# A change to a kernel

A Trainium2 kernel in raw Bass. Each change is traced through the code before it is run; then its result is given, and at the end why.

## The inputs

From the reference program:

~~~python
kernel_name = 'mk_hybrid_d1_jaxref_r8_20dd0f'
~~~

The reference program's inputs, by name, type and shape:

~~~text
L0_attn_a_x: float32 [16, 256, 128]
L0_attn_a_Wq: float32 [128, 128]
L0_attn_a_bq: float32 [128]
L0_attn_a_Wk: float32 [128, 128]
L0_attn_a_bk: float32 [128]
L0_attn_a_Wv: float32 [128, 128]
L0_attn_a_bv: float32 [128]
L0_attn_a_Wo: float32 [128, 128]
L0_attn_a_bo: float32 [128]
L0_attn_b_c_attn_w: float32 [128, 384]
L0_attn_b_c_attn_b: float32 [384]
L0_attn_b_c_proj_w: float32 [128, 128]
L0_attn_b_c_proj_b: float32 [128]
L0_ffn_gate_w: float32 [64, 128]
L0_ffn_gate_bias: float32 [64]
L0_ffn_Wg: float32 [64, 88, 128]
L0_ffn_Wu: float32 [64, 88, 128]
L0_ffn_Wd: float32 [64, 128, 88]
L0_ffn_Sg: float32 [176, 128]
L0_ffn_Su: float32 [176, 128]
L0_ffn_Sd: float32 [128, 176]
~~~

## The kernel

This version passes the check below. Parts that the changes do not touch are left out, as marked.

~~~python
from contextlib import ExitStack
import numpy as np
import concourse.bass as bass
from concourse import mybir
F32 = mybir.dt.float32
F32R = mybir.dt.float32r
F16 = mybir.dt.float16
BF16 = mybir.dt.bfloat16
I32 = mybir.dt.int32
ACT = mybir.ActivationFunctionType
ALU = mybir.AluOpType
AX = mybir.AxisListType
P = 128
D = 128
BATCH, SEQ = 16, 256
TOKENS = BATCH * SEQ
TILE = 512
NTILES = TOKENS // TILE
NSUB = TILE // P
HEADS, HD = 16, 8
QUADS = HEADS // 4
EXPERTS, INNER = 64, 88
GROUPS, GSIZE, TOP_GROUPS = 8, 8, 4
ROUTED = EXPERTS * INNER
SHARED = 2 * INNER
SHARED_UNITS = 2
# ... lines 27 to 29 left out
SCALE = 1.0 / float(np.sqrt(HD))
NSUBS = TOKENS // P
PAIRS = NSUBS // 2
U32 = mybir.dt.uint32
RUN = 4
CHUNKS = ((0, 112), (112, 96), (208, 96))
LOCAL = 304
LOCAL_PAD = 320
TILE_RUNS = 32
MTILES = 368
MGROUPS = MTILES // 4
DUMP = MTILES * TILE_RUNS
SPARE = LOCAL - P * 8 // RUN
# ... lines 43 to 48 stand in the diff
def moe_constants(pool, g, made, iota):
    steps = [0]
    def then(ins):
# ... lines 52 to 54 left out
    def quadrant(t, a, b):
        return t[a * EXPERTS:(a + 1) * EXPERTS, b * EXPERTS:(b + 1) * EXPERTS]
    for t in (g.earlier, g.same_expert, g.first_half, g.same_half):
        then(pool.memset(t[:], 0.0))
    for h in range(2):
        t = quadrant(g.earlier, h, h)
        then(pool.memset(t, 1.0))
        then(pool.affine_select(out=t, in_=t, compare_op=ALU.is_gt, fill=0.0, base=0, pattern=[[1, EXPERTS]],
# ... lines 63 to 85 left out
def layernorm(nc, g, tag, logits, constants=False):
    with ExitStack() as ctx:
        def sb(n, s, d=F32): return ctx.enter_context(nc.sbuf_tensor(f"{tag}_{n}", s, d))
        sem = g.sems(tag)
        xc = sb("xc", [P, 3, TILE])
        sq, diag, xn = (sb(n, [P, 2, TILE]) for n in ("sq", "diag", "xn"))
        sd, rstd = sb("sd", [P, 2, NSUB]), sb("rstd", [P, 2, NSUB])
        iota = sb("iota", [P, MTILES], I32) if constants else None
        mean, var, spread = [g.bank[0], g.bank[1]], g.bank[2][:, 0:NSUB], g.bank[3]
        mean_ready, centred, squared, var_ready, sd_ready, inverted, diag_ready, spread_ready, normed = (
            sem(n) for n in ("mean_ready", "centred", "squared", "var_ready", "sd_ready", "inverted", "diag_ready",
                             "spread_ready", "normed"))
        if logits:
            hi_ready, lo_ready, logits_ready = (sem(n) for n in ("hi_ready", "lo_ready", "logits_ready"))
        else:
            stored = [sem(f"stored{u}") for u in range(2)]
            made = sem("made")
# ... lines 103 to 135 left out
        def _(dve):
            for n in range(NTILES + 3):
                if n < NTILES:
# ... lines 139 to 142 left out
                    dve.tensor_tensor(xc[:, n % 3, :], g.x_res[:, n * TILE:(n + 1) * TILE], mean[n % 2],
                                      ALU.subtract).then_inc(centred, 1)
                if 1 <= n <= NTILES:
                    m = n - 1
                    dve.wait_ge(sd_ready, m + 1)
                    dve.reciprocal(rstd[:, m % 2, :], sd[:, m % 2, :]).then_inc(inverted, 1)
# ... lines 149 to 155 left out
                if 2 <= n <= NTILES + 1:
# ... lines 157 to 159 left out
                    if m >= 2:
# ... lines 161 to 164 left out
                        else:
                            dve.wait_ge(stored[m % 2], 16 * (m // 2))
                    dve.tensor_tensor(xn[:, m % 2, :], xc[:, m % 3, :], spread, ALU.mult).then_inc(normed, 1)
                if logits and n >= 3:
                    m = n - 3
                    at = slice(m * TILE, (m + 1) * TILE)
                    dve.wait_ge(hi_ready, m + 1)
                    dve.wait_ge(normed, m + 1)
                    dve.scalar_tensor_tensor(g.xl[:, at], xn[:, m % 2, :], XS, g.xh[:, at], ALU.mult,
                                             ALU.subtract).then_inc(lo_ready, 1)
        @block.scalar
        def _(act):
            for n in range(NTILES + 2):
# ... lines 178 to 188 left out
                if logits and n >= 2:
                    m = n - 2
                    act.wait_ge(normed, m + 1)
                    act.activation(g.xh[:, m * TILE:(m + 1) * TILE], xn[:, m % 2, :], ACT.Copy,
                                   scale=XS).then_inc(hi_ready, 1)
# ... lines 194 to 205 left out
def routing(nc, g, tag):
    with ExitStack() as ctx:
        def sb(n, s, d=F32): return ctx.enter_context(nc.sbuf_tensor(f"{tag}_{n}", s, d))
        sem = g.sems(tag)
# ... lines 210 to 224 left out
        (runs, before, ends, start4, both, upto, base, delta, block64) = (
            sb(n, [P, PAIRS]) for n in ("runs", "before", "ends", "start4", "both", "upto", "base", "delta", "block64"))
# ... lines 227 to 244 left out
        ps_passed = g.bank[3][0:1, 0:MTILES]
# ... lines 246 to 248 left out
        def _(act):
# ... lines 250 to 252 left out
            for k in range(8):
                act.wait_ge(turned, k + 1)
                act.activation(g.xw[:, 4 * k:4 * k + 4, :].rearrange("p b c -> p (b c)"), g.bank[k % 4].bitcast(F16),
                               ACT.Copy).then_inc(copied, 1)
            for h, dst in enumerate((g.w_hi, g.w_lo)):
                for u in range(2):
                    act.wait_ge(wT_ready, 2 * h + u + 1)
                    act.activation(dst[:, 8 * u:8 * u + 8, :].rearrange("p q t -> p (q t)"),
                                   g.bank[(6 + u, u)[h]].bitcast(F16), ACT.Copy).then_inc(wT_copied, 1)
        @block.vector
        def _(dve):
# ... lines 264 to 268 left out
            def rounded(out, src):
                link(dve.tensor_scalar(out, src, ROUND, None, ALU.add))
                link(dve.tensor_scalar(out, out, ROUND, None, ALU.subtract))
# ... lines 272 to 293 left out
            own = gs.unsqueeze(3).to_broadcast([P, NSUBS, GROUPS, GROUPS])
# ... lines 295 to 323 left out
            dve.tensor_scalar(runs[:], runs[:], ROUND, None, ALU.subtract).then_inc(runs_ready, 1)
# ... lines 325 to 338 left out
            dve.tensor_scalar(tiles[:], tiles[:], ROUND, None, ALU.subtract).then_inc(tiles_ready, 1)
            link(dve.tensor_tensor(base[:], upto[:], both[:], ALU.subtract))
            link(dve.tensor_tensor(base[:], ps_first, base[:], ALU.add))
            dve.tensor_tensor(base[:], base[:], before[:], ALU.subtract).then_inc(placed, 1)
# ... lines 343 to 345 left out
            dve.tensor_tensor(lo, work[:], hi, ALU.subtract).then_inc(halves_ready, 1)
# ... lines 347 to 349 left out
            link(dve.tensor_scalar(tile0[:], ps_tile0, float(TILE_RUNS), None, ALU.mult))
            link(dve.tensor_tensor(tile1[:], ps_tile0, tiles[:], ALU.add))
            dve.tensor_scalar(passed[:], g.ramp[0:EXPERTS, :], tile1[0:EXPERTS, 0:1], None, ALU.is_ge).then_inc(passed_ready, 1)
            link(dve.tensor_scalar(delta[:], base[:], tile0[:, 0:1], None, ALU.add))
            link(dve.tensor_scalar(block64[:], delta[:], 1.0 / 64, None, ALU.mult))
            rounded(block64[:], block64[:])
# ... lines 356 to 362 left out
                                             ALU.is_lt, ALU.mult)
            i.then_inc(owner_ready, 1)
            dve.wait_ge(nthT_ready, 1)
# ... lines 366 to 373 stand in the diff
                link(dve.tensor_copy(found[R, :, h, :, :], ps_found[h].rearrange("p (q c two) -> p q c two", c=3, two=2)))
            pair = found[R].rearrange("p q h c two -> p (q h c) two")
            link(dve.scalar_tensor_tensor(where[R].rearrange("p b c -> p (b c)"), pair[:, :, 0], 64.0, pair[:, :, 1], ALU.mult, ALU.add))
            lr = g.local_run[R].unsqueeze(1).to_broadcast([112, NSUBS, 3])
# ... lines 378 to 381 left out
            link(dve.tensor_tensor(over[R], g.local_run[R, 2:3].to_broadcast([112, NSUBS]), flat, ALU.is_ge))
# ... lines 383 to 385 left out
        def _(pe):
            for k in range(8):
                if k >= 4:
                    pe.wait_ge(copied, k - 3)
                out = g.bank[k % 4].bitcast(F16)
                for b in range(4):
                    at = slice((4 * k + b) * P, (4 * k + b + 1) * P)
# ... lines 393 to 397 left out
            pe.wait_ge(copied, 8)
# ... lines 399 to 408 left out
            for h in range(2):
                half = slice(h * EXPERTS, (h + 1) * EXPERTS)
# ... lines 411 to 427 left out
            pe.matmul(ps_passed, g.ones16[0:EXPERTS, 0:1], passed[:], start=True, stop=True).then_inc(passed_sum, 1)
# ... lines 429 to 431 left out
            for b in range(NSUBS):
                half = slice((b % 2) * EXPERTS, (b % 2 + 1) * EXPERTS)
# ... lines 434 to 438 left out
def dispatch(nc, g, tag):
    with ExitStack() as ctx:
        def sb(n, s, d=F32): return ctx.enter_context(nc.sbuf_tensor(f"{tag}_{n}", s, d))
        sem = g.sems(tag)
# ... lines 443 to 446 left out
        hh = [sb(f"hh{k}", [INNER, TILE], F16) for k in range(2)]
        hl = [sb(f"hl{k}", [INNER, TILE], F16) for k in range(2)]
        (offsets_ready, pick_ready, rows_ready, sent_act, sent_dve, gate_up, silu_done, h_ready, hh_ready, hl_ready,
         down_done, added, nth4_ready) = (sem(n) for n in (
             "offsets_ready", "pick_ready", "rows_ready", "sent_act", "sent_dve", "gate_up", "silu_done", "h_ready",
             "hh_ready", "hl_ready", "down_done", "added", "nth4_ready"))
        written = [sem(f"written{k}") for k in range(6)]
        ps_z = g.bank[0][:, 0:LOCAL]
        ps_rows = [g.psum[:, 512:1536], g.psum[:, 1536:2560]]
        ps_gate, ps_up, ps_down = g.bank[5], g.bank[6], g.bank[7]
        units = SHARED_UNITS * NTILES
        K = 3 * NSUBS
# ... lines 459 to 465 left out
        def _(pe):
            def offsets(b):
                half = slice((b % 2) * EXPERTS, (b % 2 + 1) * EXPERTS)
                if b >= 1:
# ... lines 470 to 475 stand in the diff
                if b + 1 < NSUBS:
                    offsets(b + 1)
                for c, (off, n) in enumerate(CHUNKS):
# ... lines 479 to 481 left out
                    for j in range(RUN):
                        m = pe.matmul(ps_rows[k % 2][0:n, j * 2 * D:(j + 1) * 2 * D], pick[:, b % 2, j, off:off + n],
# ... lines 484 to 491 stand in the diff
                            pe.wait_ge(free, u)
                        w_hi, w_lo = g.sgu[:, c, a:a + INNER], g.sgu[:, c, a + INNER:a + 2 * INNER]
                        pe.matmul(ps[0:INNER, :], w_hi, g.xh[:, x], start=True, stop=False)
# ... lines 495 to 511 stand in the diff
                    n = CHUNKS[c][1]
                    act.wait_ge(rows_ready, k + 1)
                    if k >= 6:
# ... lines 515 to 530 stand in the diff
                i = dve.memset(nth4[:, j:j + 1], float(j))
            i.then_inc(nth4_ready, 1)
            dve.wait_ge(nth4_ready, 1)
            def add(v):
# ... lines 535 to 546 stand in the diff
                dve.wait_ge(rows_ready, k + 1)
# ... lines 548 to 566 stand in the diff
            for b in range(NSUBS):
                for c, (off, n) in enumerate(CHUNKS):
                    k = 3 * b + c
                    wait_sent(pool, k)
                    pool.indirect_dma_start(
                        out=g.x_table, out_offset=bass.IndirectOffsetOnAxis(ap=g.row[0:n, b, c:c + 1].bitcast(U32), axis=0),
# ... lines 573 to 575 left out
def experts(nc, g, tag):
    with ExitStack() as ctx:
        def sb(n, s, d=F32): return ctx.enter_context(nc.sbuf_tensor(f"{tag}_{n}", s, d))
        sem = g.sems(tag)
        xg = [sb(f"xg{k}", [P, RUN * 2 * D], F16) for k in range(4)]
        xT = [sb(f"xT{k}", [P, 2, RUN, P], F16) for k in range(3)]
# ... lines 582 to 592 stand in the diff
        block = ctx.enter_context(nc.Block())
        @block.sync
        def _(sp):
            def load(s):
# ... lines 597 to 605 stand in the diff
                if s + 4 < G:
                    sp.wait_ge(turned, s + 1)
                    load(s + 4)
                if s >= 4:
                    store(s - 4)
            for s in range(G - 4, G):
                store(s)
            for k in range(4):
# ... lines 614 to 631 stand in the diff
                    if s >= 2:
                        pe.wait_ge(xT_ready, s - 1)
                    out = ps_T[s % 2].bitcast(F16)
                    for half in range(2):
                        for j in range(RUN):
                            k = half * RUN + j
                            m = pe.transpose(out[:, k * P:(k + 1) * P], xg[s % 4][:, (2 * j + half) * D:(2 * j + half + 1) * D],
                                             g.ident16[:])
# ... lines 640 to 670 stand in the diff
            for s in range(G + 2):
                if s < G:
                    act.wait_ge(turned, s + 1)
                    if s >= 3:
                        act.wait_ge(up_done, s - 2)
                    act.activation(xT[s % 3][:].rearrange("p h j r -> p (h j r)"), ps_T[s % 2].bitcast(F16),
                                   ACT.Copy).then_inc(xT_ready, 1)
                if 1 <= s <= G:
                    m = s - 1
                    act.wait_ge(gate_done, m + 1)
                    if m >= 3:
                        act.wait_ge(hl_ready, m - 2)
                    act.activation(h[m % 3][:], ps_gate[m % 2][0:INNER, :], ACT.Silu, scale=1.0 / (XS * WS)).then_inc(silu_done, 1)
                if s >= 2:
                    m = s - 2
                    act.wait_ge(h_ready, m + 1)
                    if m >= 3:
                        act.wait_ge(down_done, m - 2)
                    act.activation(hh[m % 3][:], h[m % 3][:], ACT.Copy).then_inc(hh_ready, 1)
        @block.vector
        def _(dve):
            for s in range(G + 4):
                if 1 <= s <= G:
                    m = s - 1
                    dve.wait_ge(up_done, m + 1)
                    dve.wait_ge(silu_done, m + 1)
                    dve.scalar_tensor_tensor(h[m % 3][:], ps_up[m % 2][0:INNER, :], HS / (XS * WS), h[m % 3][:], ALU.mult,
                                             ALU.mult).then_inc(h_ready, 1)
                if s >= 4:
                    m = s - 4
# ... lines 701 to 707 stand in the diff
                pool.wait_ge(hh_ready, m + 1)
                pool.wait_ge(h_ready, m + 1)
                if m >= 3:
                    pool.wait_ge(down_done, m - 2)
                pool.tensor_tensor(hl[m % 3][:], h[m % 3][:], hh[m % 3][:], ALU.subtract).then_inc(hl_ready, 1)
def combine(nc, g, tag, out_dram):
    with ExitStack() as ctx:
        def sb(n, s, d=F32): return ctx.enter_context(nc.sbuf_tensor(f"{tag}_{n}", s, d))
# ... lines 716 to 725 stand in the diff
        block = ctx.enter_context(nc.Block())
        @block.gpsimd
        def _(pool):
            for b in range(NSUBS):
                for c, (off, n) in enumerate(CHUNKS):
# ... lines 731 to 737 stand in the diff
        def _(pe):
            def offsets(b):
                half = slice((b % 2) * EXPERTS, (b % 2 + 1) * EXPERTS)
                if b >= 2:
                    pe.wait_ge(back_ready, b - 1)
                    pe.wait_ge(copied, b - 1)
                for c, (off, n) in enumerate(CHUNKS):
                    own = g.owner[half, b // 2, off:off + M]
                    out = ps_z[b % 2][0:M, c * P:(c + 1) * P]
                    pe.matmul(out, own, g.place[half, b // 2, :], start=True, stop=False)
                    m = pe.matmul(out, g.minus4[half, off:off + M], g.ones16[half, :], start=False, stop=True)
# ... lines 749 to 757 stand in the diff
                if b + 1 < NSUBS:
                    offsets(b + 1)
                pe.wait_ge(back_ready, b + 1)
                if b >= 2:
# ... lines 762 to 771 stand in the diff
            for b in range(NSUBS):
# ... lines 773 to 794 stand in the diff
            add(NSUBS - 1)
        if out_dram is not None:
            @block.sync
            def _(sp):
                for n in range(NTILES):
                    at = slice(n * TILE, (n + 1) * TILE)
                    sp.wait_ge(added, NSUB * (n + 1))
                    sp.dma_start(out_dram[:, at], g.x_res[:, at]).then_inc(stored, 16)
                sp.wait_ge(stored, 16 * NTILES)
def flow_attention(nc, g, ins, tag):
    with ExitStack() as ctx:
        def sb(n, s, d=F32): return ctx.enter_context(nc.sbuf_tensor(f"{tag}_{n}", s, d))
        sem = g.sems(tag)
        xa = sb("xa", [P, TILE])
# ... lines 809 to 828 left out
        (x_loaded, qkv_ready, qk_ready, v_copied, cum_ready, dots_ready, flow_ready, fcum_ready, cons_ready, cs_ready,
         alloc_ready, ccum_ready, vs_ready, qs_ready, kv_ready, kvcum_ready, mixed, o_ready, oT_ready, oT_copied,
         proj_ready, added, chain) = (sem(n) for n in (
# ... lines 832 to 841 left out
        zero = sb("zero", [P, RUN * 2 * D], F16)
        w_loaded, w_scaled, w_hi, w_lo, s_loaded, s_scaled, s_hi, zeroed, cleared = (
            sem(n) for n in ("w_loaded", "w_scaled", "w_hi", "w_lo", "s_loaded", "s_scaled", "s_hi", "zeroed", "cleared"))
# ... lines 845 to 848 left out
        def cols(s):
            t, b = s // 2, s % 2
            return slice(b * SEQ + t * P, b * SEQ + (t + 1) * P)
        @block.sync
        def _(sp):
            sp.dma_start(s_stage[:, 0, :], ins["wg"][:, ROUTED:]).then_inc(s_loaded, 16)
            sp.dma_start(s_stage[:, 1, :], ins["wu"][:, ROUTED:]).then_inc(s_loaded, 16)
            sp.dma_start(sd_stage[:], ins["wd"][ROUTED:, :].rearrange("(e p) d -> p e d", p=INNER)).then_inc(s_loaded, 16)
            with sp.Fori(0, NTILES) as i:
                sp.wait_ge(qkv_ready, 1 + i)
                sp.dma_start(xa[:], g.xn_dram[:, bass.ds(i * TILE, TILE)]).then_inc(x_loaded, 16)
                sp.wait_ge(w_lo, 1 + 3 * i)
                sp.dma_start(w_stage[0][:], ins["wg"][:, bass.ds(i * COLS, COLS)]).then_inc(w_loaded, 16)
                sp.dma_start(w_stage[1][:], ins["wu"][:, bass.ds(i * COLS, COLS)]).then_inc(w_loaded, 16)
                sp.dma_start(d_stage[:], ins["wd"][bass.ds(i * COLS, COLS), :].rearrange("(e p) d -> p e d", p=INNER)).then_inc(w_loaded, 16)
                sp.wait_ge(cleared, 1)
                for k in range(ZERO_PER):
# ... lines 866 to 872 stand in the diff
            pe.sem_inc(qkv_ready, 1)
            def running(out, src):
                pe.matmul(out[0], g.tri[:], src[0], start=True, stop=True)
                pe.matmul(out[1], g.tri[:], src[1], start=True, stop=False)
                return pe.matmul(out[1], g.ones[:], src[0], start=False, stop=True)
            with pe.Fori(0, NTILES) as i:
                pe.wait_ge(x_loaded, 16 * i + 16)
                for s in range(4):
                    x = xa[:, cols(s)]
# ... lines 882 to 892 left out
                pe.wait_ge(added, 1 + i)
                running([ps_cs[:, 0:32], ps_cs[:, 32:64]], [cs[:, 2 * t:2 * t + 2, :] for t in range(2)]).then_inc(ccum_ready, 1)
                for s in range(4):
# ... lines 896 to 899 left out
                    for c in range(2):
                        at = slice(c * 512, (c + 1) * 512)
# ... lines 902 to 914 left out
        def _(act):
            act.wait_ge(s_loaded, 48)
            act.activation(s_stage[:], s_stage[:], ACT.Copy, scale=WS)
            act.activation(sd_stage[:], sd_stage[:], ACT.Copy, scale=WS).then_inc(s_scaled, 1)
# ... lines 919 to 921 left out
            act.activation(g.sd[:, :, 0:D], sd_stage[:], ACT.Copy).then_inc(s_hi, 1)
            with act.Fori(0, NTILES) as i:
                act.wait_ge(qkv_ready, 1 + i + 1)
                act.activation(qk[:].rearrange("p s d -> p (s d)"), ps_qk, ACT.Sigmoid).then_inc(qk_ready, 1)
                act.activation(v[:].rearrange("p s d -> p (s d)"), ps_v, ACT.Copy).then_inc(v_copied, 1)
# ... lines 927 to 932 left out
                act.activation(d_stage[:], d_stage[:], ACT.Copy, scale=WS).then_inc(w_scaled, 1)
# ... lines 934 to 937 left out
                act.activation(g.wd[:, bass.ds(i * PER, PER), 0:D], d_stage[:], ACT.Copy).then_inc(w_hi, 1)
                act.wait_ge(oT_ready, i + 1)
                act.activation(oT[:], ps_oT, ACT.Copy).then_inc(oT_copied, 1)
        @block.vector
        def _(dve):
            dve.sem_inc(added, 1)
# ... lines 944 to 1023 left out
def softmax_attention(nc, g, tag):
    with ExitStack() as ctx:
        def sb(n, s, d=F32): return ctx.enter_context(nc.sbuf_tensor(f"{tag}_{n}", s, d))
        sem = g.sems(tag)
# ... lines 1028 to 1070 left out
        def _(pe):
            pe.sem_inc(v_raw, 1)
            with pe.Fori(0, NTILES) as i:
# ... lines 1074 to 1080 left out
                for s in range(4):
                    at = g.bank[7][:, s * P:(s + 1) * P]
# ... lines 1083 to 1085 left out
                for b in range(2):
                    pe.wait_ge(st_ready, NST * i + NST)
                    for q in range(QUADS):
# ... lines 1089 to 1097 left out
                        rows = slice(32 * q, 32 * q + 32)
# ... lines 1099 to 1114 left out
                for u in range(2 * QUADS + 1):
                    if u < 2 * QUADS:
# ... lines 1117 to 1125 left out
                        rows = slice(32 * q, 32 * q + 32)
# ... lines 1127 to 1185 left out
        def _(dve):
            dve.sem_inc(added, 1)
            with dve.Fori(0, NTILES) as i:
# ... lines 1189 to 1193 left out
                for n in range(NST):
                    dve.wait_ge(st_signed, i * NST + n + 1)
                    low = g.split[:, 1:2] if n < QUADS else g.split[:, 3:4]
# ... lines 1197 to 1199 left out
                for b in range(2):
# ... lines 1201 to 1210 left out
                    dve.tensor_tensor(maxrows[:, b, :, :, 25], negmax[:, b, :, :], maxrows[:, b, :, :, 24],
                                      ALU.subtract).then_inc(mrow_ready, 1)
# ... lines 1213 to 1220 left out
                for b in range(2):
                    for q in range(4):
                        dve.wait_ge(av_ready, (2 * i + b) * QUADS + q + 1)
                        dve.tensor_copy(avT[:, q, :], g.bank[6 + q % 2][:, 0:SEQ]).then_inc(av_copied, 1)
# ... lines 1225 to 1236 left out
                dve.scalar_tensor_tensor(x, g.bank[7], g.bo_b[:, 0:1], x, ALU.add, ALU.add).then_inc(added, 1)
                assert steps[0] == NLINKS, steps
def setup(nc, g, ins, tag, first):
    with ExitStack() as ctx:
        sem = g.sems(tag)
        loaded, made, inverted = sem("loaded"), sem("made"), sem("inverted")
# ... lines 1243 to 1246 left out
        def _(sp):
# ... lines 1248 to 1256 left out
            for dst, src in pairs:
                sp.dma_start(dst, src).then_inc(loaded, 16)
            sp.wait_ge(loaded, 16 * len(pairs))
# ... lines 1260 to 1297 left out
def build(nc, ins, outT):
    with ExitStack() as ctx:
# ... lines 1300 to 1302 left out
        def sems(tag):
            def sem(n):
                g.held.append(nc.alloc_semaphore(name=f"{tag}_{n}"))
                return g.held[-1]
            return sem
        g.sems = sems
        def sb(n, s, d=F32): return ctx.enter_context(nc.sbuf_tensor(n, s, d))
        g.psum = ctx.enter_context(nc.psum_tensor("psum", [P, 8 * 512], F32))
        g.bank = [g.psum[:, k * 512:(k + 1) * 512] for k in range(8)]
        g.x_res = sb("x_res", [P, TOKENS])
        g.gate_wT, g.gate_bias, g.lower8 = sb("gate_wT", [P, EXPERTS]), sb("gate_bias", [P, EXPERTS]), sb("lower8", [P, 64])
        g.wo_b, g.bo_b = sb("wo_b", [P, D]), sb("bo_b", [P, 1])
        g.ones, g.ones_d, g.ident, g.ident16, g.ln_eps = sb("ones", [P, P]), sb("ones_d", [P, P]), sb("ident", [P, P]), sb("ident16", [P, P], F16), sb("ln_eps", [P, 1])
        g.earlier, g.same_expert, g.first_half, g.same_half = (sb(n, [P, P]) for n in ("earlier", "same_expert", "first_half", "same_half"))
# ... lines 1317 to 1327 stand in the diff
            g.wq_b, g.wk_b = sc("wq_b", [P, QUADS, P]), sc("wk_b", [P, QUADS, P])
            g.bq_b, g.bk_b, g.split = sc("bq_b", [P, QUADS]), sc("bk_b", [P, QUADS]), sc("split", [P, 4])
            g.wv_b, g.bv_b = sc("wv_b", [P, D]), sc("bv_b", [1, D])
# ... lines 1331 to 1333 left out
        def moe(tag, out_dram):
            with ExitStack() as c3:
                def sk(n, s, d=F32): return c3.enter_context(nc.sbuf_tensor(f"{tag}_{n}", s, d))
                g.xh, g.xl = sk("xh", [P, TOKENS], F16), sk("xl", [P, TOKENS], F16)
                g.scores = sk("scores", [P, NSUBS * EXPERTS])
                weights = g.scores[:].bitcast(F16)
                g.w_hi = weights[:, 0:PAIRS * P].rearrange("p (q t) -> p q t", t=P)
                g.w_lo = weights[:, PAIRS * P:].rearrange("p (q t) -> p q t", t=P)
                g.xw = sk("xw", [P, NSUBS, 2 * D], F16)
# ... lines 1343 to 1349 stand in the diff
                experts(nc, g, f"{tag}_exp")
                combine(nc, g, f"{tag}_sum", out_dram)
            nc.all_engine_barrier()
# ... lines 1353 to 1413 left out
~~~

## The check

Each version is built for the chip and then run in the instruction-level simulator with its race detector on. The run must end, and the outputs must be finite and agree with the reference within bounds. A version can fail by a data race, a semaphore race, a deadlock, NaN or inf, wrong values, a read of memory that it has not written, or a refusal by the build. The simulator fills memory that was never written with NaN and refuses most reads of bytes that still belong to an earlier tile.

## Change 1, to the kernel above

~~~diff
--- before.py
+++ after.py
@@ -43,6 +43,8 @@
 RUN_ROWS = DUMP + 13 * P
 XS, WS, HS, TS = 64.0, 16.0, 16.0, 64.0
 GUW = 4 * INNER
+EW = GUW + 2 * D
+YS = 16.0
 ROUND = 12582912.0
 class Shared:
     pass
@@ -366,8 +368,7 @@
             turned_nth = g.psum[:, 2048:3072].bitcast(F16).rearrange("p (q t) -> p q t", t=P)
             dve.tensor_tensor(g.place[:], turned_nth, start4[:].unsqueeze(2).to_broadcast([P, PAIRS, P]), ALU.add)
             dve.wait_ge(passed_sum, 1)
-            dve.tensor_scalar(g.expert[:, 0, :], ps_passed, float(EXPERTS - 1), float(GUW), ALU.min, ALU.mult)
-            dve.tensor_scalar(g.expert[:, 1, :], ps_passed, float(EXPERTS - 1), float(2 * D), ALU.min, ALU.mult)
+            dve.tensor_scalar(g.expert[:], ps_passed, float(EXPERTS - 1), float(EW), ALU.min, ALU.mult)
             R = slice(0, 112)
             dve.wait_ge(found_ready, 1)
             for h in range(2):
@@ -470,6 +471,16 @@
                     pe.wait_ge(pick_ready, b)
                 pe.matmul(ps_z, g.place[half, b // 2, :], g.owner[half, b // 2, 0:LOCAL], start=True, stop=False)
                 pe.matmul(ps_z, g.ones16[half, :], g.minus4[half, 0:LOCAL], start=False, stop=True).then_inc(offsets_ready, 1)
+            def down(u):
+                c = u % SHARED_UNITS
+                pe.wait_ge(hl_ready, u + 1)
+                pe.wait_ge(hh_ready, u + 1)
+                if c == 0 and u >= 2:
+                    pe.wait_ge(added, u // SHARED_UNITS)
+                w_hi, w_lo = g.sd[:, c, 0:D], g.sd[:, c, D:2 * D]
+                pe.matmul(ps_down, w_hi, hh[u % 2][:], start=(c == 0), stop=False)
+                pe.matmul(ps_down, w_hi, hl[u % 2][:], start=False, stop=False)
+                pe.matmul(ps_down, w_lo, hh[u % 2][:], start=False, stop=(c == SHARED_UNITS - 1)).then_inc(down_done, 1)
             offsets(0)
             for b in range(NSUBS):
                 pe.wait_ge(pick_ready, b + 1)
@@ -484,8 +495,8 @@
                                       g.xw[:, b, :], start=True, stop=True)
                     m.then_inc(rows_ready, 1)
                 u, odd = divmod(b, 2)
-                c = u % SHARED_UNITS
                 if not odd:
+                    c = u % SHARED_UNITS
                     x = slice(u // SHARED_UNITS * TILE, (u // SHARED_UNITS + 1) * TILE)
                     for ps, a, free in ((ps_gate, 0, silu_done), (ps_up, 2 * INNER, h_ready)):
                         if u >= 1:
@@ -495,17 +506,16 @@
                         pe.matmul(ps[0:INNER, :], w_hi, g.xl[:, x], start=False, stop=False)
                         m = pe.matmul(ps[0:INNER, :], w_lo, g.xh[:, x], start=False, stop=True)
                     m.then_inc(gate_up, 1)
-                else:
-                    pe.wait_ge(hl_ready, u + 1)
-                    pe.wait_ge(hh_ready, u + 1)
-                    if c == 0 and u >= 2:
-                        pe.wait_ge(added, u // SHARED_UNITS)
-                    w_hi, w_lo = g.sd[:, c, 0:D], g.sd[:, c, D:2 * D]
-                    pe.matmul(ps_down, w_hi, hh[u % 2][:], start=(c == 0), stop=False)
-                    pe.matmul(ps_down, w_hi, hl[u % 2][:], start=False, stop=False)
-                    pe.matmul(ps_down, w_lo, hh[u % 2][:], start=False, stop=(c == SHARED_UNITS - 1)).then_inc(down_done, 1)
+                elif u >= 1:
+                    down(u - 1)
+            down(units - 1)
         @block.scalar
         def _(act):
+            def rounded(u):
+                act.wait_ge(h_ready, u + 1)
+                if u >= 2:
+                    act.wait_ge(down_done, u - 1)
+                act.activation(hh[u % 2][:], h[u % 2][:], ACT.Copy).then_inc(hh_ready, 1)
             for b in range(NSUBS):
                 for c in range(2):
                     k = 3 * b + c
@@ -515,16 +525,14 @@
                         act.wait_ge(written[k % 6], 16 * (k // 6))
                     act.activation(sent[0:n, k % 6, :], ps_rows[k % 2][0:n, :], ACT.Copy).then_inc(sent_act, 1)
                 u, odd = divmod(b, 2)
-                if not odd:
+                if odd:
                     act.wait_ge(gate_up, u + 1)
                     if u >= 2:
                         act.wait_ge(hl_ready, u - 1)
                     act.activation(h[u % 2][:], ps_gate[0:INNER, :], ACT.Silu, scale=1.0 / (XS * WS)).then_inc(silu_done, 1)
-                else:
-                    act.wait_ge(h_ready, u + 1)
-                    if u >= 2:
-                        act.wait_ge(down_done, u - 1)
-                    act.activation(hh[u % 2][:], h[u % 2][:], ACT.Copy).then_inc(hh_ready, 1)
+                elif u >= 1:
+                    rounded(u - 1)
+            rounded(units - 1)
         @block.vector
         def _(dve):
             for j in range(RUN):
@@ -535,12 +543,27 @@
                 dve.wait_ge(down_done, SHARED_UNITS * (v + 1))
                 x = g.x_res[:, v * TILE:(v + 1) * TILE]
                 dve.scalar_tensor_tensor(x, ps_down, 1.0 / (WS * HS), x, ALU.mult, ALU.add).then_inc(added, 1)
-            for b in range(NSUBS):
+            def choose(b):
                 dve.wait_ge(offsets_ready, b + 1)
                 if b >= 2:
                     dve.wait_ge(rows_ready, 3 * (b - 1))
                 dve.tensor_tensor(pick[:, b % 2, :, :], ps_z.unsqueeze(1).to_broadcast([P, RUN, LOCAL]),
                                   nth4[:].unsqueeze(2).to_broadcast([P, RUN, LOCAL]), ALU.is_equal).then_inc(pick_ready, 1)
+            def gated(u):
+                dve.wait_ge(gate_up, u + 1)
+                dve.wait_ge(silu_done, u + 1)
+                dve.scalar_tensor_tensor(h[u % 2][:], ps_up[0:INNER, :], HS / (XS * WS), h[u % 2][:], ALU.mult,
+                                         ALU.mult).then_inc(h_ready, 1)
+            def low(u):
+                dve.wait_ge(hh_ready, u + 1)
+                dve.wait_ge(h_ready, u + 1)
+                if u >= 2:
+                    dve.wait_ge(down_done, u - 1)
+                dve.tensor_tensor(hl[u % 2][:], h[u % 2][:], hh[u % 2][:], ALU.subtract).then_inc(hl_ready, 1)
+            choose(0)
+            for b in range(NSUBS):
+                if b + 1 < NSUBS:
+                    choose(b + 1)
                 u, odd = divmod(b, 2)
                 k = 3 * b + 2
                 n = CHUNKS[2][1]
@@ -548,19 +571,13 @@
                 if k >= 6:
                     dve.wait_ge(written[k % 6], 16 * (k // 6))
                 dve.tensor_copy(sent[0:n, k % 6, :], ps_rows[k % 2][0:n, :]).then_inc(sent_dve, 1)
-                if not odd:
-                    dve.wait_ge(gate_up, u + 1)
-                    dve.wait_ge(silu_done, u + 1)
-                    dve.scalar_tensor_tensor(h[u % 2][:], ps_up[0:INNER, :], HS / (XS * WS), h[u % 2][:], ALU.mult,
-                                             ALU.mult).then_inc(h_ready, 1)
-                else:
-                    if u >= 2 and u % SHARED_UNITS == 0:
+                if odd:
+                    gated(u)
+                elif u >= 1:
+                    low(u - 1)
+                    if u >= 3 and u % SHARED_UNITS == 1:
                         add(u // SHARED_UNITS - 1)
-                    dve.wait_ge(hh_ready, u + 1)
-                    dve.wait_ge(h_ready, u + 1)
-                    if u >= 2:
-                        dve.wait_ge(down_done, u - 1)
-                    dve.tensor_tensor(hl[u % 2][:], h[u % 2][:], hh[u % 2][:], ALU.subtract).then_inc(hl_ready, 1)
+            low(units - 1)
             add(units // SHARED_UNITS - 1)
         @block.gpsimd
         def _(pool):
@@ -582,11 +599,12 @@
         h = [sb(f"h{k}", [INNER, TILE]) for k in range(3)]
         hh = [sb(f"hh{k}", [INNER, TILE], F16) for k in range(3)]
         hl = [sb(f"hl{k}", [INNER, TILE], F16) for k in range(3)]
-        y = [sb(f"y{k}", [P, 4, D]) for k in range(4)]
+        y = [sb(f"y{k}", [P, 4, 2, D], F16) for k in range(4)]
         ps_T, ps_gate, ps_up, ps_out = ([g.bank[2 * k], g.bank[2 * k + 1]] for k in range(4))
         (turned, xT_ready, gate_done, up_done, silu_done, h_ready, hh_ready, hl_ready, down_done, y_ready) = (
             sem(n) for n in ("turned", "xT_ready", "gate_done", "up_done", "silu_done", "h_ready", "hh_ready",
                              "hl_ready", "down_done", "y_ready"))
+        yh_ready = sem("yh_ready")
         loaded = [sem(f"loaded{k}") for k in range(4)]
         stored = [sem(f"stored{k}") for k in range(4)]
         G = MGROUPS
@@ -597,9 +615,9 @@
                 sp.dma_start(xg[s % 4][:], g.x_table[s * P:(s + 1) * P, :]).then_inc(loaded[s % 4], 16)
             def store(s):
                 sp.wait_ge(y_ready, s + 1)
-                rows = g.y_table[s * P:(s + 1) * P, :].rearrange("(i r) (j d) -> j r i d", r=TILE_RUNS, d=D)
+                rows = g.y_table[s * P:(s + 1) * P, :].rearrange("(i r) (j d) -> j r i d", r=TILE_RUNS, d=2 * D)
                 for j in range(RUN):
-                    sp.dma_start(rows[j], y[s % 4][j * TILE_RUNS:(j + 1) * TILE_RUNS, :, :]).then_inc(stored[s % 4], 16)
+                    sp.dma_start(rows[j], y[s % 4][j * TILE_RUNS:(j + 1) * TILE_RUNS, :, :, :].rearrange("r i h d -> r i (h d)")).then_inc(stored[s % 4], 16)
             for s in range(4):
                 load(s)
             for s in range(G):
@@ -614,18 +632,14 @@
                 sp.wait_ge(stored[k], 16 * RUN * (G // 4))
         @block.tensor
         def _(pe):
-            gu_at, wd_at = [None] * G, [None] * G
-            def starts(kind, m, width):
-                return nc.values_load_multi_w_load_instructions(
-                    g.expert[0:1, kind, 4 * m:4 * m + 4], engines=[mybir.EngineType.PE], min_val=0,
-                    max_val=(EXPERTS - 1) * width,
-                    skip_runtime_bounds_check_because="the table holds min(count, EXPERTS - 1) times this width")[1]
+            at = [None] * G
+            we = g.we[:].rearrange("p e c -> p (e c)")
+            def part(rows, start, a, n):
+                return we[0:rows, a:(EXPERTS - 1) * EW + a + n][:, bass.ds(start, n)]
             def three(out, a_hi, a_lo, b_hi, b_lo):
                 pe.matmul(out, a_hi, b_hi, start=True, stop=False)
                 pe.matmul(out, a_hi, b_lo, start=False, stop=False)
                 return pe.matmul(out, a_lo, b_hi, start=False, stop=True)
-            gu = g.gu[:].rearrange("p e c -> p (e c)")
-            wd = g.wd[:].rearrange("p e c -> p (e c)")
             for s in range(G + 3):
                 if s < G:
                     pe.wait_ge(loaded[s % 4], 16 * (s // 4 + 1))
@@ -640,31 +654,37 @@
                     m.then_inc(turned, 1)
                 if 1 <= s <= G:
                     m_ = s - 1
-                    gu_at[m_] = starts(0, m_, GUW)
-                    wd_at[m_] = starts(1, m_, 2 * D)
+                    _, at[m_] = nc.values_load_multi_w_load_instructions(
+                        g.expert[0:1, 4 * m_:4 * m_ + 4], engines=[mybir.EngineType.PE], min_val=0, max_val=(EXPERTS - 1) * EW,
+                        skip_runtime_bounds_check_because="the table holds min(count, EXPERTS - 1) times EW")
+                    w = [[part(P, at[m_][i], k * INNER, INNER) for k in range(4)] for i in range(4)]
+                    for i in range(4):
+                        for k in range(4):
+                            pe.lower_ap(w[i][k], for_matmul_weights=True)
                     pe.wait_ge(xT_ready, m_ + 1)
-                    for ps, a, free, done in ((ps_gate, 0, silu_done, gate_done), (ps_up, 2 * INNER, h_ready, up_done)):
+                    for ps, k, free, done in ((ps_gate, 0, silu_done, gate_done), (ps_up, 2, h_ready, up_done)):
                         if m_ >= 2:
                             pe.wait_ge(free, m_ - 1)
                         for i in range(4):
-                            e = gu_at[m_][i]
                             x = xT[m_ % 3][:, :, :, i * TILE_RUNS:(i + 1) * TILE_RUNS]
-                            m = three(ps[m_ % 2][0:INNER, i * P:(i + 1) * P], gu[:, bass.ds(e + a, INNER)],
-                                      gu[:, bass.ds(e + a + INNER, INNER)], x[:, 0], x[:, 1])
+                            m = three(ps[m_ % 2][0:INNER, i * P:(i + 1) * P], w[i][k], w[i][k + 1], x[:, 0], x[:, 1])
                         m.then_inc(done, 1)
                 if s >= 3:
                     m_ = s - 3
+                    w = [[part(INNER, at[m_][i], GUW + k * D, D) for k in range(2)] for i in range(4)]
+                    for i in range(4):
+                        for k in range(2):
+                            pe.lower_ap(w[i][k])
                     pe.wait_ge(hh_ready, m_ + 1)
                     pe.wait_ge(hl_ready, m_ + 1)
                     if m_ >= 2:
                         pe.wait_ge(y_ready, m_ - 1)
                     for i in range(4):
-                        e = wd_at[m_][i]
                         c = slice(i * P, (i + 1) * P)
                         out = ps_out[m_ % 2][:, c]
-                        pe.matmul(out, hh[m_ % 3][:, c], wd[:, bass.ds(e, D)], start=True, stop=False)
-                        pe.matmul(out, hl[m_ % 3][:, c], wd[:, bass.ds(e, D)], start=False, stop=False)
-                        m = pe.matmul(out, hh[m_ % 3][:, c], wd[:, bass.ds(e + D, D)], start=False, stop=True)
+                        pe.matmul(out, hh[m_ % 3][:, c], w[i][0], start=True, stop=False)
+                        pe.matmul(out, hl[m_ % 3][:, c], w[i][0], start=False, stop=False)
+                        m = pe.matmul(out, hh[m_ % 3][:, c], w[i][1], start=False, stop=True)
                     m.then_inc(down_done, 1)
         @block.scalar
         def _(act):
@@ -701,7 +721,11 @@
                     dve.wait_ge(down_done, m + 1)
                     if m >= 4:
                         dve.wait_ge(stored[m % 4], 16 * RUN * (m // 4))
-                    dve.tensor_copy(y[m % 4][:].rearrange("p i d -> p (i d)"), ps_out[m % 2]).then_inc(y_ready, 1)
+                    out = ps_out[m % 2].rearrange("p (i d) -> p i d", d=D)
+                    dve.tensor_scalar(y[m % 4][:, :, 0, :], out, YS / (WS * HS), None, ALU.mult).then_inc(yh_ready, 1)
+                    dve.wait_ge(yh_ready, m + 1)
+                    dve.scalar_tensor_tensor(y[m % 4][:, :, 1, :], out, YS / (WS * HS), y[m % 4][:, :, 0, :], ALU.mult,
+                                             ALU.subtract).then_inc(y_ready, 1)
         @block.gpsimd
         def _(pool):
             for m in range(G):
@@ -716,10 +740,11 @@
         sem = g.sems(tag)
         W = 3 * P
         M = CHUNKS[0][1]
-        rows = sb("rows", [P, 2, 3, RUN * D])
-        weight = sb("weight", [P, 2, W])
-        back = sb("back", [P, 2, RUN, W])
-        ps_z, ps_w, ps_out = ([g.bank[2 * k], g.bank[2 * k + 1]] for k in range(3))
+        rows = sb("rows", [P, 2, 3, RUN, 2, D], F16)
+        weight = sb("weight", [P, 2, 2, W], F16)
+        back = sb("back", [P, 2, RUN, 2, W], F16)
+        ps_z, ps_out = [g.bank[0], g.bank[1]], [g.bank[6], g.bank[7]]
+        ps_w = [g.psum[:, 1024:2048], g.psum[:, 2048:3072]]
         offsets_ready, weight_ready, copied, back_ready, summed, added, stored = (
             sem(n) for n in ("offsets_ready", "weight_ready", "copied", "back_ready", "summed", "added", "stored"))
         read = [sem(f"read{k}") for k in range(6)]
@@ -731,7 +756,7 @@
                     if b >= 2 and c == 0:
                         pool.wait_ge(summed, b - 1)
                     pool.indirect_dma_start(
-                        out=rows[0:n, b % 2, c, :], out_offset=None, in_=g.y_table,
+                        out=rows[0:n, b % 2, c, :, :, :].rearrange("p j h d -> p (j h d)"), out_offset=None, in_=g.y_table,
                         in_offset=bass.IndirectOffsetOnAxis(ap=g.row[0:n, b, c:c + 1].bitcast(U32), axis=0)).then_inc(
                             read[3 * (b % 2) + c], 16)
         @block.tensor
@@ -749,9 +774,9 @@
                 m.then_inc(offsets_ready, 1)
                 for c, (off, n) in enumerate(CHUNKS):
                     own = g.owner[half, b // 2, off:off + M]
-                    out = ps_w[b % 2][0:M, c * P:(c + 1) * P]
-                    pe.matmul(out, own, g.w_hi[half, b // 2, :], start=True, stop=False)
-                    m = pe.matmul(out, own, g.w_lo[half, b // 2, :], start=False, stop=True)
+                    for k, part in enumerate((g.w_hi, g.w_lo)):
+                        m = pe.matmul(ps_w[b % 2][0:M, k * TILE + c * P:k * TILE + (c + 1) * P], own, part[half, b // 2, :],
+                                      start=True, stop=True)
                 m.then_inc(weight_ready, 1)
             offsets(0)
             for b in range(NSUBS):
@@ -762,10 +787,14 @@
                     pe.wait_ge(added, b - 1)
                 for c, (off, n) in enumerate(CHUNKS):
                     pe.wait_ge(read[3 * (b % 2) + c], 16 * (b // 2 + 1))
+                    cols = slice(c * P, (c + 1) * P)
                     for j in range(RUN):
-                        m = pe.matmul(ps_out[b % 2][:, 0:P], rows[0:n, b % 2, c, j * D:(j + 1) * D],
-                                      back[0:n, b % 2, j, c * P:(c + 1) * P], start=(c == 0 and j == 0),
-                                      stop=(c == 2 and j == RUN - 1))
+                        out = ps_out[b % 2][:, 0:P]
+                        y_hi, y_lo = rows[0:n, b % 2, c, j, 0, :], rows[0:n, b % 2, c, j, 1, :]
+                        b_hi, b_lo = back[0:n, b % 2, j, 0, cols], back[0:n, b % 2, j, 1, cols]
+                        pe.matmul(out, y_hi, b_hi, start=(c == 0 and j == 0), stop=False)
+                        pe.matmul(out, y_hi, b_lo, start=False, stop=False)
+                        m = pe.matmul(out, y_lo, b_hi, start=False, stop=(c == 2 and j == RUN - 1))
                 m.then_inc(summed, 1)
         @block.scalar
         def _(act):
@@ -773,22 +802,23 @@
                 act.wait_ge(weight_ready, b + 1)
                 if b >= 2:
                     act.wait_ge(back_ready, b - 1)
-                act.activation(weight[0:M, b % 2, :], ps_w[b % 2][0:M, 0:W], ACT.Copy,
-                               scale=1.0 / (TS * WS * HS)).then_inc(copied, 1)
+                act.activation(weight[0:M, b % 2, :, :], ps_w[b % 2][0:M, :].rearrange("p (k t) -> p k t", k=2)[:, :, 0:W],
+                               ACT.Copy).then_inc(copied, 1)
         @block.vector
         def _(dve):
             def add(b):
                 dve.wait_ge(summed, b + 1)
                 x = g.x_res[:, b * P:(b + 1) * P]
-                dve.tensor_tensor(x, ps_out[b % 2][:, 0:P], x, ALU.add).then_inc(added, 1)
+                dve.scalar_tensor_tensor(x, ps_out[b % 2][:, 0:P], 1.0 / (TS * YS), x, ALU.mult, ALU.add).then_inc(added, 1)
             for b in range(NSUBS):
                 dve.wait_ge(offsets_ready, b + 1)
                 dve.wait_ge(copied, b + 1)
                 if b >= 2:
                     dve.wait_ge(summed, b - 1)
                 for j in range(RUN):
-                    i = dve.scalar_tensor_tensor(back[0:M, b % 2, j, :], ps_z[b % 2][0:M, 0:W], float(j), weight[0:M, b % 2, :],
-                                                 ALU.is_equal, ALU.mult)
+                    i = dve.scalar_tensor_tensor(back[0:M, b % 2, j, :, :],
+                                                 ps_z[b % 2][0:M, 0:W].unsqueeze(1).to_broadcast([M, 2, W]), float(j),
+                                                 weight[0:M, b % 2, :, :], ALU.is_equal, ALU.mult)
                 i.then_inc(back_ready, 1)
                 if b >= 1:
                     add(b - 1)
@@ -866,7 +896,7 @@
                     sp.dma_start(g.x_table[bass.ds(i * (ZERO_PER * P) + k * P, P), :], zero[:]).then_inc(zeroed, 16)
             for k in range(13):
                 rows = slice(DUMP + k * P, DUMP + (k + 1) * P)
-                sp.dma_start(g.y_table[rows, :], zero[:].bitcast(F32)).then_inc(zeroed, 16)
+                sp.dma_start(g.y_table[rows, :], zero[:]).then_inc(zeroed, 16)
             sp.wait_ge(zeroed, 16 * (ZERO_PER * NTILES + 13))
         @block.tensor
         def _(pe):
@@ -1317,11 +1347,12 @@
         g.ones16, g.tri16 = sb("ones16", [P, P], F16), sb("tri16", [P, P], F16)
         g.ramp, g.minus4 = sb("ramp", [P, MTILES]), sb("minus4", [P, LOCAL_PAD], F16)
         g.local_run, g.spare_run = sb("local_run", [P, 3]), sb("spare_run", [P, NSUBS])
-        g.gu, g.wd = sb("gu", [P, EXPERTS, GUW], F16), sb("wd", [INNER, EXPERTS, 2 * D], F16)
+        g.we = sb("we", [P, EXPERTS, EW], F16)
+        g.gu, g.wd = g.we[:, :, 0:GUW], g.we[0:INNER, :, GUW:EW]
         g.sgu, g.sd = sb("sgu", [P, SHARED_UNITS, GUW], F16), sb("sd", [INNER, SHARED_UNITS, 2 * D], F16)
         g.xn_dram = nc.dram_tensor("xn_scratch", [P, TOKENS], F32, kind="Internal").ap()
         g.x_table = nc.dram_tensor("x_table", [RUN_ROWS, RUN * 2 * D], F16, kind="Internal").ap()
-        g.y_table = nc.dram_tensor("y_table", [RUN_ROWS, RUN * D], F32, kind="Internal").ap()
+        g.y_table = nc.dram_tensor("y_table", [RUN_ROWS, RUN * 2 * D], F16, kind="Internal").ap()
         def constants(c2, tag):
             def sc(n, s, d=F32): return c2.enter_context(nc.sbuf_tensor(f"{tag}_{n}", s, d))
             g.wqkv_a, g.bqkv_a, g.wo_a, g.bo_a = sc("wqkv_a", [P, 3 * D]), sc("bqkv_a", [1, 3 * D]), sc("wo_a", [P, D]), sc("bo_a", [P, 1])
@@ -1343,7 +1374,7 @@
                 g.place = sk("place", [P, PAIRS, P], F16)
                 g.owner = sk("owner", [P, PAIRS, LOCAL_PAD], F16)
                 g.row = sk("row", [P, NSUBS, 3], I32)
-                g.expert = sk("expert", [1, 2, MTILES], I32)
+                g.expert = sk("expert", [1, MTILES], I32)
                 layernorm(nc, g, f"{tag}_ln", True)
                 routing(nc, g, f"{tag}_route")
                 dispatch(nc, g, f"{tag}_send")
~~~

### Trace

1. Hunks in order.
   - Constants: EW = 352 + 256 = 608, and YS = 16.
   - Routing: one `g.expert[:]` write from `ps_passed`.
   - Dispatch: PE `down(u)` a pair later, ACT silu on odd b and `rounded` on even b, DVE `choose` one ahead, `gated` odd, `low` even, `add` moved.
   - Experts: `y` becomes fp16 hi/lo with a new semaphore `yh_ready`; `store` views change; one offset per tile; `part` and `lower_ap`.
   - Combine: fp16 `rows`, `weight`, `back`; `ps_w` takes banks 2 to 5 and `ps_out` banks 6 and 7; three matmuls per run; the scale moves to `add`.
   - Flow: `zero[:]` is stored without a bitcast.
   - Build: `g.we` holds both weights with `g.gu` and `g.wd` as views; `y_table` is F16; `expert` is [1, 368].

2. Expert offsets. `ps_passed` is [1, 368] and `g.expert[:]` is [1, 368], so shapes agree. The maximum is 63·608 = 38304, exact in fp32 and stored as I32 in SBUF. The reader slices `g.expert[0:1, 4 * m_:4 * m_ + 4]`; with m_ = 91 that ends at 368. No reader of the old `kind` axis is printed.

3. Does `part` run out of bounds? The static slice has length 63·608 + n, and `bass.ds(start, n)` with start at most 38304 ends exactly there. The largest a + n is GUW + 2·D = 608, so the last byte lies inside 64·608 columns. Offsets k·88 for k = 0..3 give gate hi, gate lo, up hi, up lo, matching the old `a` and `a + INNER` with a = 0 and 176. Down uses 352 and 480.

4. Who writes `we`? Columns 352..607 are written through `g.wd`, rows 0..87 only, leaving rows 88..127 unwritten. The down reads use `part(INNER, ...)`, rows 0..87. Gate reads use 128 rows but columns below 352, the `g.gu` view. `g.wd[:, bass.ds(i * PER, PER), 0:D]` still has the same three dims. The writers of `g.gu` are in left-out lines; nothing printed contradicts the view. Space: 64·608·2 = 77824 bytes against 45056 + 32768 = 77824, no growth.

5. `lower_ap` uses the weights flag for the four gate/up operands, which `three` passes as stationary, and no flag for the down operands, which are moving. `at[m_]` is filled at s = m_ + 1 and read at s = m_ + 3, so index 0 is set at s = 1 and read at s = 3. How many registers the calls need is not printed, and the Trainium skill does not say.

6. Dispatch, pick and `ps_z`. DVE runs choose(0), choose(1), copy k = 2, choose(2), copy k = 5. PE at b waits `pick_ready` b + 1, then `offsets(b + 1)` needs that same value, so `ps_z` is overwritten only after choose(b) read it. choose(b + 1) writes slot (b + 1) % 2, last read by rows of b − 1; its wait is `rows_ready` 3b, exactly those rows. Can it block? offsets(b + 1) stands before the rows of b on PE, and needs only choose(b). For the copy of b − 1, it stands ahead of choose(b + 1) on DVE, so PE's rows of b are not starved of a bank release, whatever the left-out lines 479 to 481 wait for among earlier copies.

7. Dispatch, the h chain, first trips.
   - b = 0: PE gate(0).
   - b = 1: ACT silu(0), DVE gated(0).
   - b = 2: PE gate(1) waits `silu_done` 1 and `h_ready` 1; ACT rounded(0) waits `h_ready` 1; DVE low(0) waits `hh_ready` 1.
   - b = 3: PE down(0) waits `hl_ready` 1; ACT silu(1); gated(1).
   - b = 5: silu(2) overwrites h[0], waiting `hl_ready` 1, and low(0) itself waited for rounded(0), so both readers are done.
   
   Every awaited increment sits at an earlier b, or at the same b on an engine whose own needs are earlier.

8. Does the moved `add` deadlock with `down`? down(2) at b = 7 waits `added` 1. DVE calls add(0) at b = 6 (u = 3), after low(2), which needs `down_done` 1; add(0) needs `down_done` 2, given by down(1) at PE b = 5. Middle: down(8) at b = 19 waits `added` 4; add(3) comes at b = 18 and needs `down_done` 8, from down(7) at b = 17. Last: b = 30 has low(14) and add(6), the latter needing 14, from down(13) at b = 29; down(14) at b = 31 waits `added` 7. Then rounded(15) needs `h_ready` 16 from b = 31 and `down_done` 14; low(15), down(15), add(7) with 16 follow. The cycle never forms.

9. Buffer reuse of hh and hl: rounded(v) and low(v) both wait `down_done` v − 1, meaning down(v − 2) finished, and that down had waited for low(v − 2), the other reader of hh. Closed by `act.wait_ge(down_done, u - 1)`.

10. Experts, y. `tensor_scalar` writes the hi half after `stored` allows the slot; the second instruction reads it back. The Vector page of the Trainium skill warns that DRAIN does not make a same-engine read-after-write safe; `dve.wait_ge(yh_ready, m + 1)` is that needed wait. Only one input of each is PSUM. `y_ready` rises on the second instruction, so both reads of the bank end before PE reuses it. The store has rows[j] of [32, 4, 256] against y of [32, 4, (2·128)]; rows hold j, then half, then d. Semaphore counts for `stored` stay four DMAs per s.

11. Combine layout. `rows` is [P, 2, 3, 4, 2, 128] and each gathered row is 1024 fp16, in the same j, half, d order. Its bytes are 12288, as before; `weight` 3072 and `back` 12288 are also unchanged. All `y_table` rows are written: 92·128 = DUMP by stores, then 13·128 from `zero`, [128, 1024] F16 against 1024 columns.

12. Combine PSUM. `ps_w[0]` is banks 2 and 3 and `ps_w[1]` is banks 4 and 5; the output k·512 + c·128 stays in one bank. Each of these matmuls is alone with start and stop, so clearing written bits over the bank loses no partial sum. ACT reads [112, 2, 384] across two banks, which the advanced page allows, and all 384 columns of each were written. Reuse waits `copied` b − 1. `ps_out` uses banks 6 and 7 alone, with start only at c = 0, j = 0 and the y_hi·b_hi product, and 36 matmuls accumulate.

13. Combine, `back`. In0 is PSUM [112, 1→2, 384], in1 is fp16 SBUF [112, 2, 384], output [112, 2, 384]; one PSUM tensor, legal. `back` slot b % 2 waits `summed` b − 1; `weight` slot waits `back_ready` b − 1. Reads of 0:n with n at most 112 stay inside M. The four j writes end under the last increment; VectorE is strict FIFO and the next op does not start until its pipe empties, so the count covers them all.

14. Numbers. y holds y·16 and the weights are ·64; `1.0 / (TS * YS)` = 1/1024 restores both. If the owner columns are one-hot, each copied weight is an fp16 value already and loses nothing. Dropping y_lo·b_lo is around 2^-22 relative.

15. Weighing: no race, lost wait or bad shape was found. The riskiest new access is the read-back of y's hi half, closed by `dve.wait_ge(yh_ready, m + 1)`; the residual risk is register use by `lower_ap` and unseen lines, including one extra semaphore. A pass is expected.

Verdict before the run: it passes the check (chance of passing: 84 in 100).

### Result

The version passed the check. It also gave the right result on a Trainium2 chip.

## Why change 1 passed

A near version failed with a data race:

~~~text
PsumBankConflict: PSUM bank conflict (core 0): DVE READ(psum) and the earlier PE WRITE(psum) both use PSUM bank 7, partitions 0-31, and nothing orders them: the earlier instruction is PE instruction #1288 and engine DVE is only synchronized with PE instructions through #1285.
Prior Instruction I-2656 :  PE Matmult out=[dt.float32@psum_set+3584:[[4096, 128], [1, 512]]] in=[dt.float16@moe1_send_hh0_set:[[512, 88], [1, 512]], dt.float16@sd_set+128:[[512, 88], [1, 128]]] start_tensor_calc=False stop_tensor_calc=False tile_size=(128, 128) tile_position=(0, 0)  update:S[moe1_send_down_done]++1
[cut]
~~~

From that version to this one:

~~~diff
--- before.py
+++ after.py
@@ -579,5 +579,4 @@
                         add(u // SHARED_UNITS - 1)
             low(units - 1)
-            add(units // SHARED_UNITS - 2)
             add(units // SHARED_UNITS - 1)
         @block.gpsimd
~~~

The easiest place to break was bank 7, `ps_down`. `add` reads it on DVE, and the delayed `down` rewrites it. The order rests on two waits. DVE uses `dve.wait_ge(down_done, SHARED_UNITS * (v + 1))`, and PE uses `pe.wait_ge(added, u // SHARED_UNITS)`. They work only if each tile is added exactly once, before PE starts the next one.

In the loop, `if u >= 3 and u % SHARED_UNITS == 1:` calls add(0) at u = 3 up to add(6) at u = 15. The tail calls add(7).

The near version calls add(6) a second time, after `low(units - 1)`. Its wait, `down_done` 14, is long met. The first add(6) has already raised `added` to 7 and released down(14). So the second read has no order against down(14). The message's write has bank offset 3584 = 7·512, operand `moe1_send_hh0_set`, `sd_set+128`, no start and no stop. That is the third matmul of down(14), which has c = 0. DVE is synchronized only through #1285, likely the last row matmul of b = 31, which PE issues just before down(14) and which DVE's last `sent` copy waits for.

The message gives the ordering rule, and the Trainium skill's PSUM page says a PE write meeting a VectorE read in one bank and quadrant is a hardware error. The second add would also add to tile 6 once more whatever sum bank 7 then holds, its own or a partial sum of tile 7 (not run separately).

The trace in hindsight. The forecast was right. Step 8 decided it: it follows add(0), add(3), add(6) and add(7) with the right `down_done` and `added` values, though it asks about deadlock and leaves the bank 7 race implicit.

Step 13 is false in "the next op does not start until its pipe empties". The Vector page adds that "A next op that is not held starts earlier" and that the DRAIN is not a data-visibility fence. Strict FIFO order is what remains to support the last increment.

Steps 4, 5 and 6 rested in part on left-out lines: the `g.gu` writers, the register count and the bank waits. The pass settles that the build accepts `lower_ap` and the registers, and that no such wait blocks.

To carry over. When a consumer of a reused PSUM bank is moved within a software-pipelined loop, list every call with its index, tail included. Check that each runs once and finishes before the increment that releases the bank's next writer.
